# A change to a kernel

A Trainium2 kernel in raw Bass. Each change is traced through the code before it is run; then its result is given, and at the end why.

## The inputs

The reference program's inputs, by name, type and shape:

~~~text
L0_attn_x: float32 [4, 1024, 256]
L0_attn_W_in: float32 [1024, 256]
L0_attn_conv_w: float32 [512, 1, 3]
L0_attn_conv_b: float32 [512]
L0_attn_W_xproj: float32 [96, 512]
L0_attn_W_dt: float32 [512, 64]
L0_attn_b_dt: float32 [512]
L0_attn_A_log: float32 [16]
L0_attn_D: float32 [512]
L0_attn_W_out: float32 [256, 512]
L0_ffn_router_w: float32 [8, 256]
L0_ffn_router_b: float32 [8]
L0_ffn_expert_w: float32 [8, 256, 256]
L0_ffn_expert_b: float32 [8, 256]
L1_attn_wq: float32 [256, 1024]
L1_attn_wk: float32 [256, 1024]
L1_attn_wv: float32 [256, 1024]
L1_attn_wo: float32 [1024, 256]
L1_attn_proj: float32 [64, 64]
L1_attn_w1: float32 [256, 1024]
L1_attn_b1: float32 [1024]
L1_attn_w2: float32 [1024, 256]
L1_attn_b2: float32 [256]
L1_attn_g1: float32 [256]
L1_attn_beta1: float32 [256]
L1_attn_g2: float32 [256]
L1_attn_beta2: float32 [256]
L1_ffn_wqkv: float32 [2, 256, 1536]
L1_ffn_q_scale: float32 [2, 64]
L1_ffn_k_scale: float32 [2, 64]
L1_ffn_wo: float32 [2, 512, 256]
L1_ffn_ln_g: float32 [2, 256]
L1_ffn_ln_b: float32 [2, 256]
L1_ffn_w1: float32 [2, 256, 1364]
L1_ffn_b1: float32 [2, 1364]
L1_ffn_w2: float32 [2, 682, 256]
L1_ffn_b2: float32 [2, 256]
~~~

## The kernel

This version passes the check below. Parts that the changes do not touch are left out, as marked.

~~~python
import concourse.bass as bass
from concourse import mybir
from contextlib import ExitStack
import numpy as np
FP32 = mybir.dt.float32
BF16 = mybir.dt.bfloat16
ALU = mybir.AluOpType
ACT = mybir.ActivationFunctionType
AX = mybir.AxisListType
P = 128
B, L, D = 4, 1024, 256
T = B * L
# ... lines 13 to 16 left out
NT = T // P
LP = L + 1
EPS = 1e-5
HID, NS, RANK = 512, 16, 64
CT = HID // P
E = 8
# ... lines 23 to 28 left out
H1, DH = 16, 64
# ... lines 30 to 33 left out
MASKED = -1e30
class Turn:
    def __init__(self, pair, side):
        self.pair, self.side = pair, side
        self.i = pair * 2 + side
    def next(self):
        return Turn(self.pair, 1) if self.side == 0 else Turn(self.pair + 1, 0)
    def before(self):
        return Turn(self.pair, 0) if self.side else Turn(self.pair - 1, 1)
# ... lines 43 to 46 left out
    def __init__(self, sem, per=1, credit=0):
        self.sem, self.per, self.credit = sem, per, credit * per
    def at(self, i, k=None):
        return i * self.per + (self.credit + (self.per if k is None else k))
class Transfers:
    def __init__(self, sems, per=1, credit=0):
        self.sems, self.per, self.credit = sems, 16 * per, 16 * per * credit
    def at(self, turn, back=0):
        return turn.pair * self.per + (self.credit + self.per * (1 - back))
# ... lines 56 to 59 left out
        for sem in (c.sems if isinstance(c, Transfers) else [c.sem]):
# ... lines 61 to 65 left out
    def __init__(self, nc, ctx, tag, earlier=()):
        self.nc, self.ctx, self.tag, self.sems, self.earlier = nc, ctx, tag, [], earlier
# ... lines 68 to 73 left out
        self.sems.extend(sem for sem, total in pending)
# ... lines 75 to 81 left out
    def counter(self, name, per=1, credit=0):
        return Counter(self.sem(name), per, credit)
    def transfer(self, name, per=1, credit=0):
        return Transfers([self.sem(f"{name}{s}") for s in range(2)], per, credit)
    def lasting_transfer(self, name, per=1, credit=0):
# ... lines 87 to 93 left out
    def transfer(self, name, per=1):
        return Transfers([self.sem(f"{name}{s}") for s in range(2)], per)
    def counter(self, name, per=1):
        return Counter(self.sem(name), per)
class Weights:
# ... lines 99 to 101 left out
    def sb(self, name, shape, dt=FP32):
        return self.memory.enter_context(self.nc.sbuf_tensor(f"{self.tag}_{name}", shape, dt))
def tiles_of(rows):
    return rows.rearrange("(t p) d -> p t d", p=P)
def block_rows(stream, turn, shift=0):
# ... lines 107 to 111 left out
        last = nc.vector.bn_stats(sums[:, t, :], x[:, t, :])
# ... lines 113 to 116 left out
        last = nc.vector.bn_aggr(mv[:, t, :], sums[:, t, :])
# ... lines 118 to 125 left out
        last = nc.vector.tensor_scalar(out[:, t, :], x[:, t, :], mv[:, t, 0:1], rstd[:, t:t + 1],
                                       ALU.subtract, ALU.mult)
# ... lines 128 to 131 left out
def state_space_stage(nc, tag, w, src, dst, ident, ident_src, padded, sorted_rows, memory, following):
    XR = RANK + 2 * NS
    R = 2 * NS
    N = 2 * B
# ... lines 136 to 149 left out
        sums, mv, rstd = s.sb("sums", [P, TX, 6]), s.sb("mv", [P, TX, 2]), s.sb("rstd", [P, TX])
# ... lines 151 to 161 left out
        weighted = s.sb("weighted", [P, 2, HID])
# ... lines 163 to 404 left out
            def hidden(k, d):
                act.wait_ge(tp_ready.sem, tp_ready.at(k, d + 1))
                nc.scalar.activation(hT[:, k % 2, d, 0:BLK], pf[d][:, :], ACT.Copy).then_inc(hT_ready.sem, 1)
# ... lines 408 to 1089 left out
class MoeStart(Start):
    def __init__(self, nc, memory, tag, w, src, sorted_rows, blocks, ident):
        super().__init__(nc, tag)
        self.w, self.src, self.sorted_rows, self.m, self.ident = w, src, sorted_rows, blocks, ident
        self.zeros = blocks.zeros
        cut = [0]
        def sb(name, shape, dt=FP32):
            return memory.enter_context(nc.sbuf_tensor(f"{tag}_{name}", shape, dt))
# ... lines 1098 to 1100 left out
        self.earlier, self.ones, self.limits = share(P), share(P), share(E * NT)
# ... lines 1102 to 1110 left out
        self.sums, self.mv, self.log_var = sb("sums", [P, TB, 6]), sb("mv", [P, TB, 2]), sb("log_var", [P, TB])
# ... lines 1112 to 1139 left out
        for to, frm in ((self.router[:, :, :], w["router"].rearrange("(k p) n -> p k n", p=P)),
                        (self.router_b[:, :], w["router_b"].partition_broadcast(P)),
                        (self.first[:, :], w["first"].partition_broadcast(P)), (self.tokens[:, :], w["tokens"]),
                        (self.zeros[:, 0:self.RANKS], w["ranks"])):
# ... lines 1144 to 1193 left out
    def transposes(self, pe, k, banks):
        pe.wait_ge(self.x_in[k], 16)
        if k:
            pe.wait_ge(self.hT_ready.sem, self.hT_ready.at(k - 1))
        for d in range(KD):
            for t in range(TB):
                last = self.nc.tensor.transpose(banks[d][:, t * P:(t + 1) * P], self.rows(k)[:, t, d * P:(d + 1) * P], self.ident)
        last.then_inc(self.tp_ready.sem, 1)
    def hidden(self, act, k, banks):
        act.wait_ge(self.tp_ready.sem, self.tp_ready.at(k))
        if k >= 2:
            act.wait_ge(self.routed.sem, self.routed.at(k - 2))
        for d in range(KD):
            last = self.nc.scalar.activation(self.m.hT_all[:, k % 2, d, 0:BLK], banks[d][:, :], ACT.Copy)
        last.then_inc(self.hT_ready.sem, 1)
# ... lines 1209 to 1240 left out
        nc, step = self.nc, [0]
# ... lines 1242 to 1275 left out
        nc.tensor.matmul(places, self.earlier, hot, start=True, stop=False)
# ... lines 1277 to 1288 left out
        rows, done = self.rows(k), self.wide_free if k in (2, 3) else self.scattered
# ... lines 1290 to 1302 left out
        ahead = s.sb("ahead", [1, E, NT])
        tiles, ends, skip = s.sb("tiles", [1, E]), s.sb("ends", [1, E]), s.sb("skip", [1, E])
# ... lines 1305 to 1307 left out
        columns, start_row = s.sb("columns", [1, EXTRA], mybir.dt.int32), s.sb("start_row", [1, EXTRA], mybir.dt.int32)
# ... lines 1309 to 1367 left out
            def hidden(j):
                act.wait_ge(tile_tp.sem, tile_tp.at(j))
                if j >= AHEAD:
                    act.wait_ge(tile_made.sem, tile_made.at(j - AHEAD))
                nc.scalar.activation(tile_hidden(j), tp[j % 2][:, 0:D].rearrange("p (k t) -> p k t", t=P), ACT.Copy)\
                  .then_inc(tile_hT.sem, 1)
# ... lines 1374 to 1453 left out
            def transposes(j):
                pe.wait_ge(tile_n.sem, tile_n.at(j))
                if j >= 2:
                    pe.wait_ge(tile_hT.sem, tile_hT.at(j - 2))
                for k in range(KD):
                    last = nc.tensor.transpose(tp[j % 2][:, k * P:(k + 1) * P], m.n[:, j % AHEAD, k * P:(k + 1) * P], ident)
                last.then_inc(tile_tp.sem, 1)
# ... lines 1461 to 1495 left out
class LinMemory:
    def __init__(self, nc, memory):
        def sb(name, shape):
            return memory.enter_context(nc.sbuf_tensor(f"lin_{name}", shape, FP32))
# ... lines 1500 to 1504 left out
        self.sums, self.mv = sb("sums", [P, 1, 6]), sb("mv", [P, 1, 2])
# ... lines 1506 to 1513 left out
        self.own, self.src, self.m, self.ident = own, src, memory, ident
# ... lines 1515 to 1524 left out
        for side in range(2):
# ... lines 1526 to 1586 left out
    def transposes(self, pe, bank):
        pe.wait_ge(self.n_ready.sem, self.n_ready.at(0))
        for k in range(KD):
            last = self.nc.tensor.transpose(bank[:, k * P:(k + 1) * P], self.m.n[:, k * P:(k + 1) * P], self.ident)
        last.then_inc(self.tp_ready.sem, 1)
    def hidden(self, dve, bank):
        dve.wait_ge(self.tp_ready.sem, self.tp_ready.at(0))
        for k in range(KD):
            last = self.nc.vector.tensor_scalar(self.m.hT[:, k, :], bank[:, k * P:(k + 1) * P], self.own.gain[:, k:k + 1],
                                                self.own.offset[:, k:k + 1], ALU.mult, ALU.add)
        last.then_inc(self.hT_ready.sem, 1)
# ... lines 1598 to 1658 left out
        for vec, to in ((w["gain"], self.gain), (w["offset"], self.offset)):
            sp.dma_start(to[:, :], vec.rearrange("(k p) -> p k", p=P),
                         allow_slow_non_contiguous=True).then_inc(self.loaded, 16)
def linear_attention_stage(nc, tag, own, src, dst, ident, upcoming, memory, scores, attnT, y, started, following, pending, earlier):
    PR = H1 // 2
    GP = 4
    VW = DH + 1
    LAST = PR - 1
    BANKS = [slice(0, 2 * LAST, 2), slice(1, 2 * LAST, 2), slice(2 * LAST, H1)]
    HALVES = [slice(0, DH), slice(DH, P)]
    with ExitStack() as ctx:
# ... lines 1670 to 1675 left out
        wqk, minus_half, eps, x, sums, mv, rstd, rstd2 = m.wqk, m.minus_half, m.eps, m.x, m.sums, m.mv, m.rstd, m.rstd2
# ... lines 1677 to 1681 left out
        pa = [s.ps(f"pa{k}", [P, 512]) for k in range(2)]
# ... lines 1683 to 1816 left out
            def hidden(turn):
                dve.wait_ge(tp_ready.sem, tp_ready.at(turn.i))
                for k in range(KD):
                    last = nc.vector.tensor_scalar(hT[:, k, :], pt[:, k * P:(k + 1) * P], gain[:, k:k + 1],
                                                   offset[:, k:k + 1], ALU.mult, ALU.add)
                last.then_inc(hT_ready.sem, 1)
# ... lines 1823 to 1890 left out
        def _(pe):
            give_turn(pe, tp_ready, proj_ready)
            def transposes(turn):
                pe.wait_ge(n_ready.sem, n_ready.at(turn.i))
                pe.wait_ge(hT_ready.sem, hT_ready.at(turn.i - 1))
                pe.wait_ge(y_ready.sem, y_ready.at(turn.i - 2))
                for k in range(KD):
                    last = nc.tensor.transpose(pt[:, k * P:(k + 1) * P], n[:, k * P:(k + 1) * P], ident)
                last.then_inc(tp_ready.sem, 1)
# ... lines 1900 to 1922 left out
            def scores_of(turn, g):
# ... lines 1924 to 1929 left out
                for a in range(GP):
                    for j in range(2):
                        half = slice(j * DH, (j + 1) * DH)
                        ins = nc.tensor.matmul(score_banks[2 * g + j][:, a * P:(a + 1) * P],
# ... lines 1934 to 1937 left out
            def body(turn, before, more, more2):
# ... lines 1939 to 1958 left out
                for r in range(LAST if not opens(i) else 0):
                    for j in range(2):
                        for half in HALVES:
                            nc.tensor.matmul(pc[j][half, r * VW:(r + 1) * VW], qkT[HALVES[j], side, 0, r, half],
                                             state[HALVES[j], r, j * VW:(j + 1) * VW], start=(r == 0), stop=False,
                                             skip_group_check=True)
                for r in range(LAST):
                    for j in range(2):
                        for half in HALVES:
                            ins = nc.tensor.matmul(pc[j][half, r * VW:(r + 1) * VW], scores[:, 2 * r + j, half],
                                                   v[:, side, 2 * r + j, :], start=opens(i), stop=True,
                                                   skip_group_check=True)
# ... lines 1971 to 1978 left out
                for j in range(2):
                    for half in HALVES:
                        ins = nc.tensor.matmul(pc[2][half, j * VW:(j + 1) * VW], scores[:, 2 * LAST + j, half],
                                               v[:, side, 2 * LAST + j, :], start=opens(i), stop=opens(i) or j == 1,
                                               skip_group_check=True)
# ... lines 1984 to 1986 left out
                if not closes(i):
                    pe.wait_ge(k_rows_ready.sem, k_rows_ready.at(kept_until(i)))
                    pe.wait_ge(attn_ready.sem, attn_ready.at(i, 2))
                    for r in range(LAST):
                        for j, half in enumerate(HALVES):
                            ins = nc.tensor.matmul(pc[j][half, r * VW:(r + 1) * VW], k_rows[:, r, half],
# ... lines 1993 to 1996 left out
                if not closes(i):
                    for j, half in enumerate(HALVES):
                        ins = nc.tensor.matmul(pc[2][half, j * VW:(j + 1) * VW], k_rows[:, LAST, half],
# ... lines 2000 to 2015 left out
    return [(y_out.sems[side], y_out.total(NT // 2)) for side in range(2)], s.sems
# ... lines 2017 to 2021 left out
        tiles = -(-self.ff // P)
# ... lines 2023 to 2033 left out
        for v, to in ((w["gain"], self.gain), (w["offset"], self.offset)):
            sp.dma_start(to[:, :], v.rearrange("(k p) -> p k", p=P),
                         allow_slow_non_contiguous=True).then_inc(self.loaded, 16)
class BlockMemory:
    def __init__(self, nc, memory):
        def sb(name, shape):
            return memory.enter_context(nc.sbuf_tensor(f"block_{name}", shape, FP32))
        self.minus_half, self.eps = sb("minus_half", [P, TB]), sb("eps", [P, TB])
        def rows(space):
# ... lines 2043 to 2053 left out
        self.rows, self.hT_all = sb("x", [P, 3, TB, ROW]), sb("hT", [P, 2, KD, BLK + 1])
# ... lines 2055 to 2057 left out
        self.sums, self.mv, self.rstd = sb("sums", [P, TB, 6]), sb("mv", [P, TB, 2]), sb("rstd", [P, TB])
        more = sb("more", [P, 3 * TB * ROW])
# ... lines 2060 to 2070 left out
class BlockStart(Start):
    def __init__(self, nc, tag, own, src, shift, add_src, memory, ident):
        super().__init__(nc, tag)
        self.own, self.src, self.shift, self.add_src, self.m, self.ident = own, src, shift, add_src, memory, ident
        self.rows = memory.xs if shift else memory.x
# ... lines 2076 to 2080 left out
        for side in range(2):
# ... lines 2082 to 2101 left out
    def normal(self, dve):
        m = self.m
        dve.wait_ge(self.rstd_ready.sem, self.rstd_ready.at(0))
        normalise(self.nc, m.n, self.rows[:, 0, :, :], m.mv, m.rstd, TB).then_inc(self.n_ready.sem, 1)
    def transposes(self, pe, banks):
        pe.wait_ge(self.n_ready.sem, self.n_ready.at(0))
        for k in range(KD):
            for t in range(TB):
                last = self.nc.tensor.transpose(banks[k][:, t * P:(t + 1) * P], self.m.n[:, t, k * P:(k + 1) * P], self.ident)
        last.then_inc(self.tp_ready.sem, 1)
    def hidden(self, dve, banks):
        dve.wait_ge(self.own.loaded, self.own.total)
        dve.wait_ge(self.tp_ready.sem, self.tp_ready.at(0))
        for k in range(KD):
            self.nc.vector.tensor_scalar(self.m.hT[:, k, :], banks[k][:, :], self.own.gain[:, k:k + 1],
                                         self.own.offset[:, k:k + 1], ALU.mult, ALU.add)
def ffn_stage(nc, tag, glu, own, src, shift_src, add_src, out_flat, out_padded, norm_out, ident, upcoming,
# ... lines 2119 to 2123 left out
    with ExitStack() as ctx:
# ... lines 2125 to 2134 left out
        sums, mv, rstd, n, hT = memory.sums, memory.mv, memory.rstd, memory.n, memory.hT
# ... lines 2136 to 2172 left out
        def _(sp):
# ... lines 2174 to 2199 left out
            for pair in range(NBLK // 2 - 1):
                for side in range(2):
                    sp.wait_ge(res_ready.sem, res_ready.at(Turn(pair, side).i))
                    sp.wait_ge(n_ready.sem, n_ready.at(Turn(pair, side).i))
# ... lines 2204 to 2256 left out
        def _(act_eng):
            give_credit(act_eng, act_ready)
            act_eng.wait_ge(own.loaded, own.total)
            def body(turn, more):
                for m, width in enumerate(widths):
                    if glu:
# ... lines 2263 to 2268 left out
                        bank = up[2 * (m % 2) + (width == P)]
# ... lines 2270 to 2289 left out
        def _(dve):
# ... lines 2291 to 2299 left out
            def hidden(turn):
                dve.wait_ge(tp_ready.sem, tp_ready.at(turn.i))
                for k in range(KD):
                    last = nc.vector.tensor_scalar(hT[:, k, :], tp[k][:, :], gain[:, k:k + 1], offset[:, k:k + 1],
                                                   ALU.mult, ALU.add)
                last.then_inc(hT_ready.sem, 1)
# ... lines 2306 to 2368 left out
        def _(pe):
# ... lines 2370 to 2372 left out
            def transposes(turn):
                pe.wait_ge(n_ready.sem, n_ready.at(turn.i))
                pe.wait_ge(hT_ready.sem, hT_ready.at(turn.i - 1))
                for k in range(KD):
                    for t in range(TB):
                        last = nc.tensor.transpose(tp[k][:, t * P:(t + 1) * P], n[:, t, k * P:(k + 1) * P], ident)
                last.then_inc(tp_ready.sem, 1)
            def body(turn, more):
                pe.wait_ge(hT_ready.sem, hT_ready.at(turn.i))
                for m, width in enumerate(widths):
# ... lines 2383 to 2387 left out
                    for g in range(1 + (glu and width == P)):
                        bank = up[2 * (m % 2) + g] if glu else up[m % 4]
# ... lines 2390 to 2435 left out
class WindowWeights(Weights):
# ... lines 2437 to 2442 left out
    def load(self, sp):
# ... lines 2444 to 2448 left out
        for at, vec in ((0, "q_scale"), (1, "k_scale")):
            sp.dma_start(self.scales[:, at * DH:(at + 1) * DH], w[vec].partition_broadcast(P)).then_inc(self.loaded, 16)
            for j in range(2):
                to = (2 + at) * DH + j * (DH // 2)
# ... lines 2453 to 2455 left out
class WindowMemory:
    def __init__(self, nc, memory, blocks):
        def sb(name, shape):
            return memory.enter_context(nc.sbuf_tensor(f"tile_{name}", shape, FP32))
# ... lines 2460 to 2465 left out
        self.straight, self.turned = sb("straight", [P, 2, INNER]), sb("turned", [P, 2, INNER])
# ... lines 2467 to 2470 left out
class WindowStart(Start):
    def __init__(self, nc, tag, own, src, memory, ident):
        super().__init__(nc, tag)
        self.own, self.src, self.m, self.ident = own, src, memory, ident
# ... lines 2475 to 2477 left out
        self.proj_ready, self.sq_ready = self.counter("proj_ready", per=3), self.counter("sq_ready", per=2)
        self.rot_ready, self.sum_ready = self.counter("rot_ready", per=2), self.counter("sum_ready", per=2)
# ... lines 2480 to 2483 left out
        for side in range(2):
# ... lines 2485 to 2496 left out
        for side in range(2):
# ... lines 2498 to 2500 left out
    def transposes(self, pe, banks):
        pe.wait_ge(self.own.loaded, self.own.total)
        pe.wait_ge(self.x_in.sems[0], self.x_in.at(Turn(0, 0)))
        for k in range(KD):
            last = self.nc.tensor.transpose(banks[0][:, k * P:(k + 1) * P], self.m.xs[:, 0, k * P:(k + 1) * P], self.ident)
        last.then_inc(self.tp_ready.sem, 1)
    def hidden(self, act, banks):
        act.wait_ge(self.tp_ready.sem, self.tp_ready.at(0))
        self.nc.scalar.activation(self.m.hT[:, :, :], banks[0][:, 0:KD * P].rearrange("p (k t) -> p k t", t=P),
                                  ACT.Copy).then_inc(self.hT_ready.sem, 1)
    def project(self, pe, banks, g):
        if g == 0:
            pe.wait_ge(self.hT_ready.sem, self.hT_ready.at(0))
        elif g == 2:
            pe.wait_ge(self.rot_ready.sem, self.rot_ready.at(0, 1))
            pe.wait_ge(self.sq_ready.sem, self.sq_ready.at(0, 1))
# ... lines 2517 to 2520 left out
    def rotate(self, dve, banks, j):
        m, bank, half = self.m, banks[1 - j], DH // 2
# ... lines 2523 to 2533 left out
        last.then_inc(self.rot_ready.sem, 1)
    def square(self, act, banks, j):
        act.wait_ge(self.rot_ready.sem, self.rot_ready.at(0, j + 1))
        self.nc.scalar.activation(self.m.squares[:, j, :], banks[1 - j][:, :], ACT.Square).then_inc(self.sq_ready.sem, 1)
    def square_sums(self, dve):
        dve.wait_ge(self.sq_ready.sem, self.sq_ready.at(0))
        self.nc.vector.tensor_reduce(self.m.ss[:, :, :], self.m.squares[:, :, :].rearrange("p j (h d) -> p j h d", d=DH),
                                     AX.X, ALU.add).then_inc(self.ss_ready.sem, 1)
    def rotation(self, pool):
        m = self.m
        for j in range(2):
            pool.wait_ge(self.rot_ready.sem, self.rot_ready.at(0, j + 1))
# ... lines 2546 to 2559 left out
    def query_rows(self, pe, banks):
        pe.wait_ge(self.sum_ready.sem, self.sum_ready.at(0, 1))
        pe.wait_ge(self.rot_ready.sem, self.rot_ready.at(0))
        pe.wait_ge(self.sq_ready.sem, self.sq_ready.at(0))
# ... lines 2564 to 2566 left out
    def queries(self, act, banks):
# ... lines 2568 to 2582 left out
    def keys(self, dve, banks):
# ... lines 2584 to 2586 left out
def window_attention_stage(nc, tag, own, src, dst, ident, upcoming, memory, started, following, pending, earlier):
    PR = H2 // 2
    with ExitStack() as ctx:
# ... lines 2590 to 2596 left out
        hT, squares, ss, rn, straight, turned = memory.hT, memory.squares, memory.ss, memory.rn, memory.straight, memory.turned
        rotated, k_unit, qT, kT, v, y = memory.rotated, memory.k_unit, memory.qT, memory.kT, memory.v, memory.y
        highest, nbias = s.sb("highest", [P, 2, 2, 2]), s.sb("nbias", [P, 2, 2, 2])
        probs = s.sb("probs", [P, H2, 2 * P])
        den, rden = s.sb("den", [P, H2]), s.sb("rden", [P, H2])
        probsT = s.sb("probsT", [P, H2, 2, P])
        third = s.sb("third", [P, H2, DH])
        v_of = [v[:, 0, :, :], third[:, :, :], v[:, 1, :, :]]
        oT = s.sb("oT", [P, PR, P])
        pa = [s.ps(f"pa{k}", [P, 512]) for k in range(2)]
        sc = [s.ps(f"sc{k}", [P, 2, 2 * P]) for k in range(2)]
        pp = [s.ps(f"pp{k}", [P, 512]) for k in range(2)]
        po = s.ps("po", [P, 512])
# ... lines 2610 to 2613 left out
        proj_ready, sq_ready = s.counter("proj_ready", per=3), s.counter("sq_ready", per=2, credit=1)
        ss_steps, rn_ready = s.counter("ss_steps", per=2, credit=1), s.counter("rn_ready", per=2, credit=1)
        kept_ready = s.counter("kept_ready", per=2)
        rot_ready, sum_ready = s.counter("rot_ready", per=2, credit=1), s.counter("sum_ready", per=2, credit=1)
        k_unit_ready = s.counter("k_unit_ready")
        v_ready = s.counter("v_ready", credit=1)
        qkt_ready = s.counter("qkt_ready", per=2, credit=1)
        qT_ready, kT_ready = s.counter("qT_ready"), s.counter("kT_ready")
        st_ready, max_ready, nb_ready = s.counter("st_ready", per=4), s.counter("max_ready", per=4), s.counter("nb_ready", per=4)
        exp_ready = s.counter("exp_ready", per=8, credit=1)
        scaled = s.counter("scaled", per=8, credit=1)
        pt_ready = s.counter("pt_ready", per=4, credit=1)
        p_even, p_odd = s.counter("p_even", per=2), s.counter("p_odd", per=2)
        ot_made, rden_ready, oT_ready = s.counter("ot_made"), s.counter("rden_ready", per=2), s.counter("oT_ready", credit=1)
        out_ready, y_ready = s.counter("out_ready"), s.counter("y_ready", credit=3)
        y_out = s.lasting_transfer("y_out", credit=1)
        block = ctx.enter_context(nc.Block())
        def key_runs(turn, a):
            if turn.i < 2:
                return [(at, P) for at in (side * P for side in tiles_seen(turn))]
            if turn.side:
                return [(a * DH, 2 * P - DH)]
            own, ahead = (0, (a + 1) * DH), (P + a * DH, P - a * DH)
            return [own] if len(tiles_seen(turn)) == 1 else [own, ahead]
        def tiles_seen(turn):
            return (turn.side,) if turn.i % (L // P) == 0 else (0, 1)
# ... lines 2640 to 2645 stand in the diff
                at = turn.i * P + turn.pair // (NT // 2 // B)
                return at
            def load(turn):
                at = row(turn)
# ... lines 2650 to 2652 left out
            def start(turn, copies):
                for to, frm in copies:
                    sp.dma_start(to, frm).then_inc(x_in.sems[turn.side], 16)
# ... lines 2656 to 2666 left out
            def body(turn, before, more, more2):
                if more2 and turn.pair:
                    sp.wait_ge(tp_ready.sem, tp_ready.at(turn.i))
                    sp.wait_ge(table_ready.sem, table_ready.at(turn.i))
                    start(Turn(turn.pair + 1, turn.side), load(Turn(turn.pair + 1, turn.side)))
# ... lines 2672 to 2680 left out
            for side in range(2):
                sp.wait_ge(y_ready.sem, y_ready.at(NT - 2 + side))
                store(Turn(NT // 2 - 1, side))
        @block.gpsimd
        def _(pool):
# ... lines 2686 to 2693 left out
            def rotation(turn):
                for j in range(2):
                    pool.wait_ge(rot_ready.sem, rot_ready.at(turn.i, j + 1))
                    pool.wait_ge(qkt_ready.sem, qkt_ready.at(turn.i - 1, j + 1))
                    nc.gpsimd.tensor_tensor(rotated[:, j, :], straight[:, j, :], turned[:, j, :], ALU.add).then_inc(sum_ready.sem, 1)
# ... lines 2699 to 2703 left out
            def scale(turn, g):
                pool.wait_ge(rden_ready.sem, rden_ready.at(turn.i, g + 1))
                for j in range(2):
                    for r in range(2):
                        head = 4 * g + 2 * r + j
                        of = probs[:, head, keys_seen(turn)]
                        nc.gpsimd.tensor_scalar(of, of, rden[:, head:head + 1], 1.0, ALU.mult, ALU.mult).then_inc(scaled.sem, 1)
            def body(turn, before, more, more2):
# ... lines 2712 to 2718 left out
                if more2:
                    front(Turn(turn.pair + 1, turn.side))
                if turn.i == NT - 3:
# ... lines 2722 to 2724 left out
        def _(act):
            give_credit(act, hT_ready, sq_ready, v_ready, exp_ready)
            give_turn(act, hT_ready, sq_ready, v_ready, qT_ready)
            def hidden(turn):
                act.wait_ge(tp_ready.sem, tp_ready.at(turn.i))
                nc.scalar.activation(hT[:, :, :], pt[:, 0:KD * P].rearrange("p (k t) -> p k t", t=P), ACT.Copy).then_inc(hT_ready.sem, 1)
            def square(turn, j):
                act.wait_ge(rot_ready.sem, rot_ready.at(turn.i, j + 1))
                act.wait_ge(ss_steps.sem, ss_steps.at(turn.i - 1, 2 - j))
                nc.scalar.activation(squares[:, j, :], pa[j][:, :], ACT.Square).then_inc(sq_ready.sem, 1)
            def queries(turn):
                act.wait_ge(qkt_ready.sem, qkt_ready.at(turn.i, 1))
                nc.scalar.activation(qT[:, :, :], pp[0][:, :].rearrange("p (r t) -> p r t", t=P), ACT.Copy).then_inc(qT_ready.sem, 1)
            def values(turn):
                act.wait_ge(proj_ready.sem, proj_ready.at(turn.i, 3))
                nc.scalar.activation(v_of[turn.i % 3], pa[0][:, :].rearrange("p (h d) -> p h d", d=DH),
# ... lines 2741 to 2747 stand in the diff
                        probs[:, head, keys_seen(turn)], sc[j][:, r, keys_seen(turn)], ACT.Exp, bias=nbias[:, g, j, r:r + 1],
                        scale=rn[:, turn.side, 0, head:head + 1], accum_out=den[:, head:head + 1]).then_inc(exp_ready.sem, 1)
            def columns(turn, g):
                act.wait_ge(pt_ready.sem, pt_ready.at(turn.i, 2 * g + 1))
# ... lines 2752 to 2762 stand in the diff
                    if turn.i >= 2:
                        act.wait_ge(ot_made.sem, ot_made.at(turn.i - 2))
                    values(turn)
                exps(turn, 0, 0)
                exps(turn, 0, 1)
                if more:
                    square(turn.next(), 0)
                if before:
# ... lines 2771 to 2780 stand in the diff
            hidden(Turn(0, 1))
            trailing(act, body)
            columns(Turn(NT // 2 - 1, 1), 1)
        @block.vector
        def _(dve):
            give_credit(dve, ss_steps, rot_ready, oT_ready, y_ready, y_out)
            give_turn(dve, ss_steps, rot_ready, k_unit_ready, kT_ready)
            def rotate(turn, j):
# ... lines 2789 to 2796 left out
                nc.vector.tensor_tensor(heads(straight[:, j, :]), heads(pa[j][:, :]), of_table(j * DH, DH), ALU.mult)
                for a in range(2):
                    last = nc.vector.tensor_tensor(heads(turned[:, j, :])[:, :, a * half:(a + 1) * half],
                                                   heads(pa[j][:, :])[:, :, (1 - a) * half:(2 - a) * half],
                                                   of_table((2 + j) * DH + a * half, half), ALU.mult)
                last.then_inc(rot_ready.sem, 1)
            def square_sums(turn, j):
                dve.wait_ge(sq_ready.sem, sq_ready.at(turn.i, j + 1))
# ... lines 2805 to 2828 left out
                highest_of(1, 0)
                dve.wait_ge(rn_ready.sem, rn_ready.at(turn.i))
                bias_of(0)
                highest_of(1, 1).then_inc(max_ready.sem, 1)
                bias_of(1)
# ... lines 2834 to 2851 stand in the diff
                dve.wait_ge(scaled.sem, scaled.at(turn.i - 1, 4 * g + 4))
                nc.vector.reciprocal(rden[:, heads], den[:, heads]).then_inc(rden_ready.sem, 1)
            def residual(turn):
                dve.wait_ge(out_ready.sem, out_ready.at(turn.i))
                dve.wait_ge(res_in.sems[turn.side], res_in.at(turn))
                dve.wait_ge(y_out.sems[turn.side], y_out.at(turn, back=1))
                nc.vector.tensor_tensor(y[:, turn.side, :], x[:, turn.side, :], pt[:, 0:D], ALU.add).then_inc(y_ready.sem, 1)
            def body(turn, before, more, more2):
# ... lines 2860 to 2863 left out
                else:
                    following.hidden(dve, pa)
                reciprocals(turn, 0)
                if before:
                    columns(turn.before(), 1)
                if turn.i >= 2:
                    residual(Turn(turn.pair - 1, turn.side))
# ... lines 2871 to 2875 left out
                if before:
# ... lines 2877 to 2893 left out
        def _(pe):
# ... lines 2895 to 2897 left out
            def transposes(turn):
                pe.wait_ge(x_in.sems[turn.side], x_in.at(turn))
                pe.wait_ge(hT_ready.sem, hT_ready.at(turn.i - 1))
                pe.wait_ge(y_ready.sem, y_ready.at(turn.i - 4))
                for k in range(KD):
                    last = nc.tensor.transpose(pt[:, k * P:(k + 1) * P], xs[:, turn.side, k * P:(k + 1) * P], ident)
                last.then_inc(tp_ready.sem, 1)
            def project(turn, g):
                bank = pa[g % 2]
# ... lines 2907 to 2909 left out
                elif g == 1:
                    pe.wait_ge(rot_ready.sem, rot_ready.at(turn.i - 1, 2))
                    pe.wait_ge(sq_ready.sem, sq_ready.at(turn.i - 1, 2))
                else:
                    pe.wait_ge(rot_ready.sem, rot_ready.at(turn.i, 1))
                    pe.wait_ge(sq_ready.sem, sq_ready.at(turn.i, 1))
                for k in range(KD):
                    last = nc.tensor.matmul(bank[:, :], hT[:, k, :], wqkv[:, k, g * INNER:(g + 1) * INNER],
                                            start=(k == 0), stop=(k == KD - 1))
                last.then_inc(proj_ready.sem, 1)
            def scores(turn, g):
                i = turn.i
                if g == 0:
                    pe.wait_ge(qT_ready.sem, qT_ready.at(i))
                    pe.wait_ge(kT_ready.sem, kT_ready.at(i))
# ... lines 2925 to 2929 left out
                for r in range(2):
                    for a in range(2):
                        for at, width in key_runs(turn, a):
                            for j in range(2):
                                rows, queries = slice(j * DH, (j + 1) * DH), slice(a * DH, (a + 1) * DH)
                                keys = kT[rows, 2 * g + r, :, :].rearrange("p s t -> p (s t)")
                                ins = nc.tensor.matmul(sc[j][queries, r, at:at + width], qT[rows, 2 * g + r, queries],
                                                       keys[:, at:at + width], start=True, stop=True, skip_group_check=True)
                                if r == 1 and a == 1 and (at, width) == key_runs(turn, a)[-1]:
# ... lines 2939 to 2947 stand in the diff
                        pe.wait_ge(read.sem, read.at(i, 1))
                    elif i:
# ... lines 2950 to 2961 stand in the diff
                for r in range(PR):
                    last = nc.tensor.transpose(pp[0][:, r * P:(r + 1) * P], rotated[:, 0, r * P:(r + 1) * P], ident)
                last.then_inc(qkt_ready.sem, 1)
                pe.wait_ge(k_unit_ready.sem, k_unit_ready.at(turn.i))
                pe.wait_ge(p_odd.sem, p_odd.at(previous.i, 1))
# ... lines 2967 to 2987 stand in the diff
                if half:
                    last.then_inc(out_ready.sem, 1)
            def begin_output(turn, hidden):
                pe.wait_ge(oT_ready.sem, oT_ready.at(turn.i))
                pe.wait_ge(y_ready.sem, y_ready.at(turn.i - 1))
                if hidden is not None:
                    pe.wait_ge(hT_ready.sem, hT_ready.at(hidden.i))
                output(turn, 0)
            def body(turn, before, more, more2):
# ... lines 2997 to 3000 left out
                else:
                    pe.wait_ge(v_ready.sem, v_ready.at(turn.i))
                    pe.wait_ge(rot_ready.sem, rot_ready.at(turn.i))
                    pe.wait_ge(sq_ready.sem, sq_ready.at(turn.i))
                    following.transposes(pe, pa)
                if before:
                    columns(turn.before(), 1)
# ... lines 3008 to 3017 stand in the diff
                if more:
                    heads_to_rows(turn.next(), turn)
                if before:
                    output(turn.before(), 1)
# ... lines 3022 to 3028 stand in the diff
def rotary_tables():
    f = np.float32
    half = np.arange(0, DH, 2, dtype=f)
    inv = (f(1.0) / np.power(f(10000.0), half / f(DH))).astype(f)
# ... lines 3033 to 3039 left out
    full = [np.concatenate([-a if n >= 2 else a, a], axis=1) for n, a in enumerate(parts)]
    return np.tile(np.concatenate(full, axis=1).astype(f), (B, 1))
def window_masks():
    t, j = np.arange(P)[:, None], np.arange(P)[None, :]
    own, before = np.where(j <= t, 0.0, MASKED), np.where(j >= t, 0.0, MASKED)
    return np.concatenate([own, before, before, own], axis=1).astype(np.float32)
def program(nc, a, out):
    def scratch(name, rows):
        return nc.dram_tensor(name, (rows, D), FP32).ap()
# ... lines 3049 to 3053 left out
    with nc.sbuf_tensor("ident", [P, P], FP32) as ident_sb, ExitStack() as memory:
        ident = ident_sb[:, :]
# ... lines 3056 to 3085 left out
        tiles = WindowMemory(nc, memory, blocks)
# ... lines 3087 to 3091 left out
        sent, earlier = ffn_stage(nc, "mlp", False, mlp, xa, False, x2, x3, h3, True, ident, win[0], blocks, mlp_start, win_start[0],
                                  sent, earlier)
        sent, earlier = window_attention_stage(nc, "win0", win[0], h3, a0, ident, glu[0], tiles, win_start[0], glu_start[0], sent, earlier)
        win_start.append(start_window(1))
        sent, earlier = ffn_stage(nc, "glu0", True, glu[0], a0, True, None, None, f0, False, ident, win[1],
                                  blocks, glu_start[0], win_start[1], sent, earlier)
        glu_start.append(start_gated(1))
        sent, earlier = window_attention_stage(nc, "win1", win[1], f0, a1, ident, glu[1], tiles, win_start[1], glu_start[1], sent, earlier)
        sent, earlier = ffn_stage(nc, "glu1", True, glu[1], a1, True, x3, out, None, False, ident, None, blocks, glu_start[1], None,
                                  sent, earlier)
        nc.clear_and_free_semaphores(earlier + [sem for sem, total in sent] + [shared.loaded])
def gated_ffn(w1, b1, w2):
# ... lines 3104 to 3109 left out
    for g in range(2):
        whole, part = slice(g * HID2, g * HID2 + full), slice(g * HID2 + full, (g + 1) * HID2)
# ... lines 3112 to 3132 left out
    a.update(ident=np.eye(P, dtype=np.float32), first=np.arange(E, 0, -1).astype(np.float32), ranks=ranks.astype(np.float32),
             tokens=tokens.reshape(NT + EXTRA, P).T.astype(np.int32), causal=np.triu(np.ones((P, P), np.float32)),
             tables=rotary_tables(), masks=window_masks())
# ... lines 3136 to 3147 left out
~~~

## The check

Each version is built for the chip and then run in the instruction-level simulator with its race detector on. The run must end, and the outputs must be finite and agree with the reference within bounds. A version can fail by a data race, a semaphore race, a deadlock, NaN or inf, wrong values, a read of memory that it has not written, or a refusal by the build. The simulator fills memory that was never written with NaN and refuses most reads of bytes that still belong to an earlier tile.

## Change 1, to the kernel above

~~~diff
--- before.py
+++ after.py
@@ -2640,6 +2640,11 @@
         def keys_seen(turn):
             seen = tiles_seen(turn)
             return slice(seen[0] * P, (seen[-1] + 1) * P)
+        def quartered(turn):
+            return len(tiles_seen(turn)) == 2 and turn.i < NT - 3
+        HALVES = [slice(0, DH), slice(DH, P)]
+        def heads_by_half(bank):
+            return bank[:, :].rearrange("p (h s t) -> p h s t", h=4, t=DH)
         @block.sync
         def _(sp):
             def row(turn):
@@ -2741,7 +2746,7 @@
                                                 ACT.Copy).then_inc(v_ready.sem, 1)
             def exps(turn, g, j):
                 act.wait_ge(nb_ready.sem, nb_ready.at(turn.i, 2 * g + j + 1))
-                act.wait_ge(pt_ready.sem, pt_ready.at(turn.i - 1, 2 * g + j + 1))
+                act.wait_ge(pt_ready.sem, pt_ready.at(turn.i - 1, 2 * g + 2))
                 for r in range(2):
                     head = 4 * g + 2 * r + j
                     nc.scalar.activation(
@@ -2752,11 +2757,11 @@
                 if turn.i:
                     act.wait_ge(ot_made.sem, ot_made.at(turn.i - 1))
                 seen = tiles_seen(turn)
-                both = pp[0][:, :].rearrange("p (r s t) -> p r s t", r=2, t=P)
+                both = heads_by_half(pp[0])
                 if len(seen) == 2:
-                    to, frm = probsT[:, 4 * g:4 * g + 4:2, :, :], both
+                    to, frm = probsT[:, 4 * g:4 * g + 4, :, HALVES[0]], both
                 else:
-                    to, frm = probsT[:, 4 * g:4 * g + 4:2, seen[0], :], both[:, :, seen[0], :]
+                    to, frm = probsT[:, 4 * g:4 * g + 4, seen[0], HALVES[0]], both[:, :, seen[0], :]
                 nc.scalar.activation(to, frm, ACT.Copy).then_inc(p_even.sem, 1)
             def body(turn, before, more, more2):
                 if before:
@@ -2771,10 +2776,10 @@
                     columns(turn.before(), 1)
                 if more:
                     square(turn.next(), 1)
+                if more2:
+                    hidden(Turn(turn.pair + 1, turn.side))
                 exps(turn, 1, 0)
                 exps(turn, 1, 1)
-                if more2:
-                    hidden(Turn(turn.pair + 1, turn.side))
                 columns(turn, 0)
                 if more:
                     queries(turn.next())
@@ -2834,18 +2839,23 @@
             def columns(turn, g):
                 dve.wait_ge(pt_ready.sem, pt_ready.at(turn.i, 2 * g + 2))
                 seen = tiles_seen(turn)
-                both = pp[1][:, :].rearrange("p (r s t) -> p r s t", r=2, t=P)
+                both = heads_by_half(pp[1])
                 if len(seen) == 2:
-                    to, frm = probsT[:, 4 * g + 1:4 * g + 4:2, :, :], both
+                    to, frm = probsT[:, 4 * g:4 * g + 4, :, HALVES[1]], both
                 else:
-                    to, frm = probsT[:, 4 * g + 1:4 * g + 4:2, seen[0], :], both[:, :, seen[0], :]
+                    to, frm = probsT[:, 4 * g:4 * g + 4, seen[0], HALVES[1]], both[:, :, seen[0], :]
                 nc.vector.tensor_copy(to, frm).then_inc(p_odd.sem, 1)
             def keys(turn):
                 dve.wait_ge(qkt_ready.sem, qkt_ready.at(turn.i, 2))
                 nc.vector.tensor_copy(kT[:, :, turn.side, :], pp[1][:, :].rearrange("p (r t) -> p r t", t=P)).then_inc(kT_ready.sem, 1)
             def output(turn):
                 dve.wait_ge(ot_made.sem, ot_made.at(turn.i))
-                nc.vector.tensor_copy(oT[:, :, :], po[:, :].rearrange("p (r t) -> p r t", t=P)).then_inc(oT_ready.sem, 1)
+                lower, upper = [b[:, :].rearrange("p (r t) -> p r t", t=P) for b in (po, pa[1] if quartered(turn) else po)]
+                if quartered(turn):
+                    nc.vector.tensor_copy(oT[:, 0:2, :], lower[:, 0:2, :])
+                    nc.vector.tensor_copy(oT[:, 2:PR, :], upper[:, 2:PR, :]).then_inc(oT_ready.sem, 1)
+                else:
+                    nc.vector.tensor_copy(oT[:, :, :], lower).then_inc(oT_ready.sem, 1)
             def reciprocals(turn, g):
                 heads = slice(4 * g, 4 * g + 4)
                 dve.wait_ge(exp_ready.sem, exp_ready.at(turn.i, 4 * g + 4))
@@ -2939,9 +2949,7 @@
                                     ins.then_inc(st_ready.sem, 1)
             def columns(turn, g):
                 i = turn.i
-                for j in range(2):
-                    pe.wait_ge(scaled.sem, scaled.at(i, 4 * g + 2 * j + 2))
-                    read, turned = (p_odd, kT_ready) if j else (p_even, qT_ready)
+                for read, turned in ((p_even, qT_ready), (p_odd, kT_ready)):
                     if g and i < NT - 1:
                         pe.wait_ge(turned.sem, turned.at(i + 1))
                     elif g:
@@ -2950,12 +2958,26 @@
                         pe.wait_ge(read.sem, read.at(i - 1))
                     else:
                         pe.wait_ge(turned.sem, turned.at(0))
+                for j in range(2):
+                    pe.wait_ge(scaled.sem, scaled.at(i, 4 * g + 2 * j + 2))
                     for r in range(2):
                         for sd in tiles_seen(turn):
-                            at = (2 * r + sd) * P
-                            last = nc.tensor.transpose(pp[j][:, at:at + P],
-                                                       probs[:, 4 * g + 2 * r + j, sd * P:(sd + 1) * P], ident)
-                    last.then_inc(pt_ready.sem, 1)
+                            for b, keys in enumerate(HALVES):
+                                for a, queries in enumerate(HALVES):
+                                    if quartered(turn) and (a < b if sd == turn.side else b < a):
+                                        continue
+                                    at = ((2 * r + j) * 2 + sd) * DH
+                                    ins = nc.tensor.matmul(
+                                        pp[a][keys, at:at + DH],
+                                        probs[queries, 4 * g + 2 * r + j, sd * P + keys.start:sd * P + keys.stop],
+                                        ident[queries, queries], start=True, stop=True, skip_group_check=True)
+                                    if (j, r) == (1, 1) and (sd, keys) == last_turned(turn, a):
+                                        ins.then_inc(pt_ready.sem, 1)
+            def last_turned(turn, a):
+                sd = tiles_seen(turn)[-1]
+                if quartered(turn) and a == 0 and sd == turn.side:
+                    return sd, HALVES[0]
+                return sd, HALVES[1]
             def heads_to_rows(turn, previous):
                 pe.wait_ge(sum_ready.sem, sum_ready.at(turn.i, 1))
                 pe.wait_ge(p_even.sem, p_even.at(previous.i, 1))
@@ -2967,21 +2989,47 @@
                 for r in range(PR):
                     last = nc.tensor.transpose(pp[1][:, r * P:(r + 1) * P], k_unit[:, r * P:(r + 1) * P], ident)
                 last.then_inc(qkt_ready.sem, 1)
-            def weighted(turn):
+            def values_of(turn, sd):
+                return v_of[(turn.i if sd == turn.side else turn.i - 1) % 3]
+            def weighted(turn, ahead):
                 i = turn.i
                 pe.wait_ge(p_even.sem, p_even.at(i))
                 pe.wait_ge(p_odd.sem, p_odd.at(i))
                 pe.wait_ge(v_ready.sem, v_ready.at(i))
                 pe.wait_ge(oT_ready.sem, oT_ready.at(i - 1))
+                if quartered(turn):
+                    pe.wait_ge(rot_ready.sem, rot_ready.at(i + 2, 2))
+                    pe.wait_ge(sq_ready.sem, sq_ready.at(i + 2, 2))
+                    by_quarters(turn, 0)
+                    transposes(ahead)
+                    by_quarters(turn, 1).then_inc(ot_made.sem, 1)
+                    return
+                if ahead is not None:
+                    transposes(ahead)
                 seen = tiles_seen(turn)
                 for r in range(PR):
                     for sd in seen:
                         for j in range(2):
                             last = nc.tensor.matmul(po[j * DH:(j + 1) * DH, r * P:(r + 1) * P],
-                                                    v_of[(i if sd == turn.side else i - 1) % 3][:, 2 * r + j, :],
+                                                    values_of(turn, sd)[:, 2 * r + j, :],
                                                     probsT[:, 2 * r + j, sd, :], start=(sd == seen[0]),
                                                     stop=(sd == seen[-1]))
                 last.then_inc(ot_made.sem, 1)
+            def by_quarters(turn, phase):
+                for step in range(2):
+                    for whole in (True, False):
+                        for b, keys in enumerate(HALVES):
+                            second = b != phase
+                            bank, r = pa[1] if second else po, 2 * second + step
+                            sd = turn.side if whole != bool(b) else 1 - turn.side
+                            queries = slice(0, P) if whole else keys
+                            for j, rows in enumerate(HALVES):
+                                last = nc.tensor.matmul(bank[rows, r * P + queries.start:r * P + queries.stop],
+                                                        values_of(turn, sd)[keys, 2 * r + j, :],
+                                                        probsT[keys, 2 * r + j, sd, queries],
+                                                        start=(phase == 0 and step == 0 and whole), stop=(phase == 1),
+                                                        skip_group_check=True)
+                return last
             def output(turn, half):
                 for r in (0, 1) if half == 0 else (2, 3):
                     last = nc.tensor.matmul(pt[:, 0:D], oT[:, r, :], wo[:, r, :], start=(r == 0), stop=(r == PR - 1))
@@ -3008,10 +3056,11 @@
                 scores(turn, 1)
                 if more:
                     project(turn.next(), 2)
-                if more2:
-                    transposes(Turn(turn.pair + 1, turn.side))
+                ahead = Turn(turn.pair + 1, turn.side) if more2 else None
                 if before:
-                    weighted(turn.before())
+                    weighted(turn.before(), ahead)
+                elif more2:
+                    transposes(ahead)
                 columns(turn, 0)
                 if before:
                     begin_output(turn.before(), Turn(turn.pair + 1, turn.side) if more2 else None)
@@ -3022,7 +3071,7 @@
             transposes(Turn(0, 1))
             trailing(pe, body)
             columns(Turn(NT // 2 - 1, 1), 1)
-            weighted(Turn(NT // 2 - 1, 1))
+            weighted(Turn(NT // 2 - 1, 1), None)
             begin_output(Turn(NT // 2 - 1, 1), None)
             output(Turn(NT // 2 - 1, 1), 1)
     return [(y_out.sems[side], y_out.total(NT // 2)) for side in range(2)], s.sems
~~~

### Trace

1. Hunks in order.
- Helpers: `quartered(turn)` (two tiles seen and `turn.i < NT - 3`, NT = 32, so i ≤ 28), `HALVES`, `heads_by_half` (a 512-column bank as 4 heads × 2 tiles × 64).
- ACT `exps`: the wait on `pt_ready` goes from `2g+j+1` to `2g+2`.
- ACT `columns`: copies pp[0] to `probsT[:, 4g:4g+4, :, HALVES[0]]`.
- ACT `body`: `hidden(ahead)` moves in front of `exps(turn, 1, ...)`.
- DVE `columns`: pp[1] to `HALVES[1]`. DVE `output`: po plus pa[1] when quartered.
- PE `columns`: 64×64 matmuls against `ident`, bank chosen by query half; `last_turned` picks the increments.
- PE `weighted(turn, ahead)`, `by_quarters`, `values_of`: po and pa[1], with `transposes(ahead)` inside.
- PE `body` and tail: call changes.

2. Does the PE `columns` layout match its readers? Output offset is `((2 * r + j) * 2 + sd) * DH`: local head h = 2r+j, tile sd, 64 queries. For h=3, sd=1 this is 448, ending at 512, within one bank. `heads_by_half` splits (h s t) with h=4, t=64, so s=2: the same order. Each target slice is [P, 4, 2, 64], and with one tile seen both sides are [P, 4, 64]. The operands `probs[queries, ..]` and `ident[queries, queries]` start on the same partition, 0 or 64. The identity's diagonal block keeps query order, so `pp[a][keys, t]` is the transpose of query half a. Output partitions start at 0 or 64. These are legal tile positions and the layout agrees.

3. Can two row tiles write one bank together? The Trainium skill's PSUM page warns that different row tiles may not write one bank at the same time. Here query half a is the row tile and `pp[a]` is the bank, so row tile 0 writes only pp[0] and row tile 1 only pp[1]. Each `start=True` clears bits, not data, and nothing accumulates in these banks. No conflict arises.

4. Do the `pt_ready` increments mean what their waiters assume? Last (j, r) is (1,1) and the last sd is 1 when two tiles are seen.
- i=1 (side 1, own tile sd=1): blocks (b0,a0), (b0,a1), (b1,a1); (b1,a0) is skipped. `last_turned` gives a=0 → HALVES[0], a=1 → HALVES[1]. Increments come at (b0,a0), then (b1,a1).
- i=2 (side 0, sd=1 is the previous tile): (b0,a0), (b1,a0), (b1,a1); increments at (b1,a0), then (b1,a1).
- i=0, i=8, i=16, i=24 and i=29..31: no skips; b1,a0 and then b1,a1.

Every call therefore gives two increments, pp[0] first, and no later pp[0] write follows the first. ACT waits `2 * g + 1` and reads pp[0]; DVE waits `2 * g + 2` and reads pp[1]. While ACT reads, PE may still write only pp[1]. Matmuls complete in program order, as the TensorE page states, so the last one covers its predecessors.

5. Is `probs` overwritten early? The first increment now leaves a=1 reads of both j pending. `act.wait_ge(pt_ready.sem, pt_ready.at(turn.i - 1, 2 * g + 2))` waits for the second, which covers all of them.

6. Are pp[0] and pp[1] free when PE begins? The loop `for read, turned in ((p_even, qT_ready), (p_odd, kT_ready))` runs all its waits before any matmul. For g=0 at i=5 it waits both copies of turn 4; for g=1, `qT_ready` and `kT_ready` of turn 6. Those conversions need `heads_to_rows(6)`, issued on PE in body 5, before `columns(5, 1)` in body 6. This closes.

7. What of the skipped blocks, which the copies still read? ACT copies all of pp[0], including partitions 64–127 of the own tile. `heads_to_rows` had filled all 128 partitions and 512 columns of pp[0] and pp[1] for every quartered turn, so the stale contents are finite and written. The skill says bytes that a clearing matmul does not write keep their data and stay readable. The stale blocks land in `probsT`; step 8 asks whether anything reads them.

8. Does `by_quarters` sum the right blocks? For i=5, side=1:
- phase 0, b=0: po, r=step; whole → own tile, queries 0:128; not whole → previous tile, queries 0:64.
- phase 0, b=1: pa[1], r=2+step; whole → previous, 0:128; not whole → own, 64:128.
- phase 1 swaps the banks: b=1 on po, b=0 on pa[1].

Own keys half 1 meets only queries half 1, previous keys half 0 only queries half 0. Those are exactly the blocks step 4 wrote, so no stale block is read. The omitted products are masked, as `key_runs` for side 1, `(a * DH, 2 * P - DH)`, also omits them.

9. Are the accumulation flags right? In po the first writes are phase 0, step 0, whole, r=0, j=0 and j=1, both `start=True`; they clear quadrants 0–1 and 2–3 respectively. Then r=0 partial adds; step 1 whole at r=1 finds clear bits and overwrites; its partial adds; phase 1 adds everywhere. pa[1] starts likewise at r=2. The j halves are different quadrants, so neither clears the other's bits. DVE reads po columns 0:256 and pa[1] columns 256:512, exactly those written.

10. Can row tiles collide here? Within a phase, b=0 and b=1 use different banks. Between phases the same bank changes row tile, but `transposes(ahead)` runs there with all 128 rows into pt, and matmuls keep order. The non-quartered path keeps K=128.

11. Is pa[1] free and later protected? It holds `project(i+2, 1)`, read by `rotate(.,1)` and `square(.,1)`. `rot_ready.at(i + 2, 2)` and `sq_ready.at(i + 2, 2)` wait for both. At i=28, i+2=30 exists, and ahead is turn 31, so `ahead` is never None there. `project(., 2)` uses pa[0]. The next pa[1] writer on PE comes after `begin_output`, which waits `oT_ready.at(turn.i)`, raised by the DVE copy from pa[1]. The first DVE copy carries no increment, but VectorE is strict FIFO and the second does.

12. Do the new waits close a cycle? ACT `hidden(ahead)` needs PE `transposes(ahead)`, inside `weighted(before)`. Its waits: `p_even(before)` and square of the next turn precede `hidden` on ACT; `v_ready(before)` is from the prior body; `oT_ready(i-1)` is from DVE's prior body; `p_odd` is from DVE `columns(before, 1)`; `y_ready` is from `residual`, which follows it. Then `rot_ready(i+2, 2)`: ACT `square(next, 1)` already waited for it before `exps(turn, 1, .)`, so in the passing code it cannot sit behind `reciprocals(turn, 1)` on DVE. Whether it sits ahead of DVE `output(before)` rests on left-out lines; nothing printed contradicts it.

13. Moved `hidden`: it overwrites `hT`, last read by `project(next, 2)`, which PE issues before `transposes(ahead)`. The wait on `tp_ready` orders it. `probsT` reuse: ACT waits `ot_made(i-1)`; DVE's wait on `pt_ready` of turn i covers the earlier `weighted(before)` on PE, which completes in order.

14. Weighing: no fault is found in layout, flags, counts or bank use. The riskiest new access is pa[1] as a second output bank, closed by the `rot_ready`/`sq_ready` waits before it and `oT_ready` in `begin_output` after. The remaining doubt is a deadlock through the unseen DVE order. The forecast is a pass.

Verdict before the run: it passes the check (chance of passing: 82 in 100).

### Result

The version failed with a data race.

~~~text
PsumBankConflict: PSUM bank conflict (core 0): PE WRITE(win0_pa1) and the earlier PE WRITE(win0_pa1) both use PSUM bank 1, partitions 0-31, and nothing orders them: the earlier instruction is PE instruction #11610 and engine PE is only synchronized with PE instructions through #11577. PSUM collision: two Tensor Engine matmuls from different row tiles (stationary operands at SBUF partitions 64 and 0, tiling mode 64x64) write the same PSUM bank quadrant (partitions 0-63 and 0-63) without ordering. The PE array runs different row tiles of one tiling mode concurrently; on trn2 this is NRT error 1004 (PSUM_COLLISION) at 4 or more fp32 columns per matmul and silently wrong sums at 1-2 columns.
Prior Instruction I-32754 :  PE Matmult out=[dt.float32@win0_pa1_set+448:[[512, 64], [1, 64]]] in=[dt.float32@win0_probsT_set+132800:[[2048, 64], [1, 64]], dt.float32@win0_third_set+33152:[[512, 64], [1, 64]]] start_tensor_calc=False stop_tensor_calc=False tile_size=(64, 64) tile_position=(64, 0) 
Current Instruction I-32761 :  PE Matmult out=[dt.float32@win0_pa1_set+256:[[512, 64], [1, 128]]] in=[dt.float32@win0_probsT_set+1152:[[2048, 64], [1, 128]], dt.float32@win0_third_set+256:[[512, 64], [1, 64]]] start_tensor_calc=False stop_tensor_calc=True tile_size=(64, 64) tile_position=(0, 0) 
~~~

## Trying a fix

The message names two PE writes to `win0_pa1`, partitions 0-63: the earlier from row tile 64 at +448, the later from row tile 0 at +256. In `by_quarters`, `second = b != phase` makes phase 0 write pa[1] from key half 1 and phase 1 from key half 0. +448 is r=3, queries 64:128; +256 opens phase 1 at r=2. po changes row tile likewise. Only `transposes(ahead)` lies between the phases, and step 10 took queue order for sufficient; PE knows completion only through #11577. A repair can make PE wait for phase 0 before phase 1. The last transpose already raises `tp_ready` and follows every phase 0 matmul, so waiting for its count covers both banks without another semaphore. `columns` keeps one row tile per bank.

~~~diff
--- before.py
+++ after.py
@@ -3003,4 +3003,5 @@
                     by_quarters(turn, 0)
                     transposes(ahead)
+                    pe.wait_ge(tp_ready.sem, tp_ready.at(ahead.i))
                     by_quarters(turn, 1).then_inc(ot_made.sem, 1)
                     return
~~~

Matmuls complete in program order, so `tp_ready.at(ahead.i)` shows phase 0 complete in both pa[1] and po. ACT `hidden` waits the same count, and the transpose that supplies it is issued before the new wait, so no cycle or miscount is added. The next phase 0 is already ordered by `oT_ready`. The failure came at turn 1, the first quartered turn, so a later fault may still be hidden; that is the main doubt. Chance of passing: 88 in 100.

The patched version passed the check.

The run confirms that waiting for `tp_ready.at(ahead.i)` orders phase 1 after phase 0, in pa[1] and in po, and the check found no later fault; the patched version was not run on a chip. The patch cures the fault. It gives up the overlap of phase 1 with the tail of `transposes(ahead)`, whose completion phase 1 does not need. The quarters and the placement of the transposes stay. No other place needs mending.

## Why change 1 failed

The deciding rule is on the Trainium skill's PSUM page: different row tiles must not write one bank at the same time, and software must synchronise them. Before the change `probsT[:, ...]` was contracted over all 128 rows, so these lines had no row tiles.

By that page a chip may be exposed too: both widths exceed the 4 columns at which error 1004 was measured. Whether the intervening transposes would separate the pair on silicon was not tested.

The trace in hindsight. Step 10 saw the row tile change and still dismissed it with "matmuls keep order". Program order was taken for separation in time. The skill describes row-tiled matmuls as concurrent, starting about 4 ns apart. The waits inside `transposes` are on `x_in`, `hT_ready` and `y_ready.at(turn.i - 4)`; none is raised by phase 0, whose call carries no increment at all.

Step 9's "phase 1 adds everywhere" leaned on the same unproved order. Step 3 asked the right question, but only of pp, where each bank has one row tile. Step 5 misstated what is pending: `for j in range(2)` is the outer loop, so the first increment, at (j, r) = (1, 1), already covers every j=0 read and leaves only a=1 blocks of that last head; the wait it approved is still sufficient. Step 12's doubt about deadlock did not come true: the patched version ran to the end.

To carry over. When a matmul is split along its contraction into row tiles, list the row tiles that write each PSUM bank quadrant; where two different ones of one tiling mode do, look for a wait between them on a completion semaphore that covers the earlier one, or an explicit drain, and do not count program order or intervening matmuls as either.
